# A change to a kernel

A Trainium2 kernel in raw Bass. Each change is traced through the code before it is run; then its result is given, and at the end why.

## The inputs

The reference program's inputs, by name, type and shape:

~~~text
x: float32 [1250, 512]
src: int32 [40000]
dst: int32 [40000]
edge_weight: float32 [40000]
L0_gnn_W_self: float32 [512, 512]
L0_gnn_W_neigh: float32 [512, 512]
L0_gnn_bias: float32 [512]
L0_gnn_gamma: float32 [512]
L0_gnn_beta: float32 [512]
L0_mix_Wq: float32 [512, 512]
L0_mix_bq: float32 [512]
L0_mix_Wk: float32 [512, 512]
L0_mix_bk: float32 [512]
L0_mix_Wv: float32 [512, 512]
L0_mix_bv: float32 [512]
L0_mix_Wo: float32 [512, 512]
L0_mix_bo: float32 [512]
L0_mix_W1: float32 [512, 256]
L0_mix_b1: float32 [256]
L0_mix_W2: float32 [256, 512]
L0_mix_b2: float32 [512]
L0_mix_g1: float32 [512]
L0_mix_be1: float32 [512]
L0_mix_g2: float32 [512]
L0_mix_be2: float32 [512]
L0_ffn_Wg: float32 [512, 16]
L0_ffn_bg: float32 [16]
L0_ffn_We: float32 [16, 512, 512]
L0_ffn_be: float32 [16, 512]
L1_gnn_W_conv: float32 [512, 128]
L1_gnn_b_conv: float32 [128]
L1_gnn_W_lin: float32 [128, 512]
L1_gnn_b_lin: float32 [512]
L1_mix_Wq: float32 [512, 512]
L1_mix_bq: float32 [512]
L1_mix_Wk: float32 [512, 512]
L1_mix_bk: float32 [512]
L1_mix_Wv: float32 [512, 512]
L1_mix_bv: float32 [512]
L1_mix_Wo: float32 [512, 512]
L1_mix_bo: float32 [512]
L1_mix_temperature: float32 [1]
L1_ffn_ln_g: float32 [512]
L1_ffn_ln_b: float32 [512]
L1_ffn_w_r: float32 [8, 512]
L1_ffn_b_r: float32 [8]
L1_ffn_W1: float32 [8, 512, 2048]
L1_ffn_b1: float32 [8, 2048]
L1_ffn_W2: float32 [8, 2048, 512]
L1_ffn_b2: float32 [8, 512]
~~~

## The kernel

This version passes the check below. Parts that the changes do not touch are left out, as marked.

~~~python
from contextlib import ExitStack, contextmanager
import concourse.bass as bass
from concourse import mybir
ALU = mybir.AluOpType
ACT = mybir.ActivationFunctionType
F32 = mybir.dt.float32
# ... lines 7 to 12 stand in the diff
KD = D // P
NODES = 1250
NT = 125
T = NODES // NT
HEADS, DH = 8, 64
LN_EPS = 1e-5
FLOW_EPS = 1e-6
EDGES = 40000
EP = EDGES // NT
BUCKET = 32
NB = -(-NODES // BUCKET)
GROUP = 512
NG = (EDGES + NB * (GROUP - 1)) // GROUP
NG += NG % 2
CHUNKS = GROUP // P
# ... lines 28 to 33 stand in the diff
GCN = 128
FULL_TILES = 2 * NODES // P
SLOT_TILES = (2 * NODES + EXPERTS * (P - 1)) // P
class Steps:
    def __init__(self, engine, semaphore):
        self.engine, self.semaphore = engine, semaphore
        self.before, self.done, self.round, self.per_round = 0, 0, None, 0
    def count(self):
        if self.round is None:
            return self.before + self.done
        return self.round * self.per_round + (self.before + self.done)
    def step(self, instruction):
        instruction.then_inc(self.semaphore, 1)
        self.done += 1
    def settle(self):
        self.engine.wait_ge(self.semaphore, self.count())
    def link(self, instruction):
        self.step(instruction)
        self.settle()
    @contextmanager
    def rounds(self, n, per_round):
        self.before, self.done = self.before + self.done, 0
        with self.engine.Fori(0, n) as j:
            self.round, self.per_round = j, per_round
            yield j
            assert self.done == per_round, (self.done, per_round)
        self.before, self.done, self.round = self.before + n * per_round, 0, None
def staggered(steps, per_round, first, second, third, n=T, ways=2):
# ... lines 62 to 67 left out
    rounds = (n - 3) // ways
# ... lines 69 to 82 left out
def is_tile(t, n):
    return isinstance(t, int) and t == n
def tile(a, t):
    return a[0:NT, t, :] if isinstance(t, int) else a[0:NT, bass.ds(t, 1), :].squeeze(1)
# ... lines 87 to 92 left out
class Memory:
    def __init__(self, nc, stack, prefix=""):
        self.nc, self.stack, self.prefix, self.numbers = nc, stack, prefix, []
        if prefix:
            stack.callback(self.clear)
    def sb(self, name, shape, dtype=F32):
        return self.stack.enter_context(self.nc.sbuf_tensor(self.prefix + name, shape, dtype))
    def psum(self, name, shape, dtype=F32):
        return self.stack.enter_context(self.nc.psum_tensor(self.prefix + name, shape, dtype))
    def sem(self, name):
        semaphore = self.stack.enter_context(self.nc.semaphore(self.prefix + name))
        self.numbers.append(semaphore.num)
        return semaphore
    def clear(self):
        first = self.numbers[0]
        for i, number in enumerate(self.numbers):
            if i + 1 == len(self.numbers) or self.numbers[i + 1] != number + 1:
                self.nc.gpsimd.sem_clear(range(first, number + 1))
                first = self.numbers[min(i + 1, len(self.numbers) - 1)]
class Norm:
    def __init__(self, m, name):
        self.stats = m.sb(name + "_stats", [P, T, 6])
        self.mean, self.diff, self.var, self.std, self.rstd = (
            m.sb(f"{name}_{n}", [P, T]) for n in ("mean", "diff", "var", "std", "rstd"))
        self.var_ready = m.sem(name + "_var_ready")
        self.std_ready = m.sem(name + "_std_ready")
# ... lines 119 to 147 left out
        std, var = (a[0:NT, :] if t is None else column(a, t) for a in (self.std, self.var))
        nc.scalar.activation(std, var, ACT.Sqrt).then_inc(self.std_ready, 1)
# ... lines 150 to 293 stand in the diff
        self.x, self.xn = m.sb("x_rows", [P, T, D]), m.sb("xn_rows", [P, T, D])
        self.ones, self.ident = m.sb("ones", [P, P]), m.sb("ident", [P, P])
        self.before, self.iota = m.sb("before", [P, P]), m.sb("iota", [P, ONE_HOT])
        self.records = m.sb("records", [P, EP, 4])
        self.edge_slot = m.sb("edge_slot", [P, EP], U32)
        self.slots, self.gates = m.sb("slots", [P, 2, T], U32), m.sb("gates", [P, 2, T])
        self.dinv = m.sb("dinv", [P, T])
        self.group_offset = m.sb("group_offset", [1, NG], I32)
        self.x_loaded = m.sem("x_loaded")
# ... lines 303 to 308 stand in the diff
def load_matrix(sp, buffer, matrix, arrived):
    sp.dma_start(buffer[:], matrix.rearrange("(k p) n -> p k n", p=P)).then_inc(arrived, 16)
def load_row(sp, buffer, vector, arrived):
    sp.dma_start(buffer[:], vector.partition_broadcast(P)).then_inc(arrived, 16)
def flow_attention(nc, A, g):
    with ExitStack() as stack:
        m = Memory(nc, stack, "fa_")
        w = {n: m.sb(n, [P, KD, D]) for n in ("Wq", "Wk", "Wv", "Wo")}
# ... lines 317 to 323 stand in the diff
        turned = m.sb("turned", [P, 2, KD, NT])
        hidden = m.sb("hidden", [P, 2, 2, NT])
        sink, source = m.sb("sink", [P, T, HEADS]), m.sb("source", [P, T, HEADS])
        to_sink, to_source = m.sb("to_sink", [P, T, HEADS]), m.sb("to_source", [P, T, HEADS])
        share, e_sum = m.sb("share", [P, T, HEADS]), m.sb("e_sum", [P, HEADS])
# ... lines 329 to 338 stand in the diff
                 "d_in d_turned d_ready d_done d_out f_in f_turned f_ready h_done h_ready f_done f_out chain")
        s = {n: m.sem(n) for n in names.split()}
        block = stack.enter_context(nc.Block())
        def out(ps, t_rows=NT):
# ... lines 343 to 348 stand in the diff
                load_row(sp, rows[n], A["L0_mix_" + n], s["weights"])
            load_matrix(sp, w["Wo"], A["L0_mix_Wo"], s["weights"])
# ... lines 351 to 369 stand in the diff
            with c.rounds(T // 2, 2) as j:
                for u in range(2):
                    t = j * 2 + u
                    c.step(n1.apply(nc, tile(g.xn, t), tile(g.x, t), t))
# ... lines 374 to 377 left out
            def prepare(t, u):
# ... lines 379 to 381 left out
                v.tensor_tensor(work[r, u, :], work[r, u, :], rows["be1"][r, :], ALU.add).then_inc(s["in_ready"], 1)
            def add_biases(t, u):
                for name, ps, to in (("q", ps_a, q), ("k", ps_b, k), ("v", ps_c, v_)):
                    dve.wait_ge(s[name + "_done"], t + (3 if name == "v" else 1))
# ... lines 386 to 392 stand in the diff
                        t = j * 2 + u
                        for buf, a, b_, to in ((work, q, k_sum, sink_to), (work2, k, q_sum, source_to)):
                            c.step(v.scalar_tensor_tensor(buf[r, u, :], tile(a, t), FLOW_EPS, b_[r, :], ALU.add, ALU.mult))
# ... lines 396 to 434 left out
            c.step(v.memset(kv_t[:], 0.0))
            dve.wait_ge(s["kv_done"], 1)
# ... lines 437 to 443 stand in the diff
            def scale_q(t, u):
                dve.wait_ge(s["d_turned"], t + 1)
                v.tensor_tensor(heads(work[r, u, :]), heads(tile(q, t)), over_head(tile(sink, t)),
                                ALU.mult).then_inc(s["d_in"], 1)
            def attended(t, u):
                dve.wait_ge(s["d_done"], t + 3)
                c.link(v.tensor_tensor(work2[r, u, :], out(ps_b), rows["bo"][r, :], ALU.add))
                v.tensor_tensor(tile(v_, t), work2[r, u, :], tile(g.xn, t), ALU.add).then_inc(s["d_out"], 1)
# ... lines 452 to 455 left out
            def prepare_ff(t, u):
# ... lines 457 to 459 left out
                v.tensor_tensor(work[r, u, :], work[r, u, :], rows["be2"][r, :], ALU.add).then_inc(s["f_in"], 1)
            def add_up(t, u):
                c.link(v.tensor_tensor(work2[r, u, :], tile(v_, t), rows["b2"][r, :], ALU.add))
                dve.wait_ge(s["f_done"], t + 3)
                v.tensor_tensor(work2[r, u, :], work2[r, u, :], ps_c[r, :], ALU.add).then_inc(s["f_out"], 1)
                dve.wait_ge(s["f_out"], t + 2)
                c.step(v.tensor_tensor(tile(g.x, t), tile(g.x, t), work2[r, u, :], ALU.add))
            staggered(c, 8, prepare_ff, nothing, add_up)
# ... lines 468 to 473 stand in the diff
                act.wait_ge(done, t + 3)
                act.wait_ge(used, t + 1)
                nc.scalar.copy(turned[:, u].rearrange("p k n -> p (k n)"), ps_t[:, u, 0:KD * NT]).then_inc(ready, 1)
            def evacuate(t, u):
                copy_turned(s["turned_out"], s["turned_ready"], s["v_done"], t, u)
            def sigmoids(t, u):
                for name, to in (("q", q), ("k", k)):
                    act.wait_ge(s[name + "_out"], t + 2)
                    nc.scalar.activation(tile(to, t), tile(to, t), ACT.Sigmoid).then_inc(s[name + "_ready"], 1)
# ... lines 483 to 485 left out
            nc.scalar.activation(to_sink[0:NT], to_sink[0:NT], ACT.Sigmoid).then_inc(s["exponent"], 1)
# ... lines 487 to 493 stand in the diff
                copy_turned(s["f_turned"], s["f_ready"], s["h_done"], t, u)
            def gelu(t, u):
                act.wait_ge(s["h_done"], t + 3)
                act.wait_ge(s["f_done"], t + 1)
                nc.scalar.activation(hidden[:, u, 0, :], ps_a[:, 0:NT], ACT.Gelu, bias=b1[:, 0:1]).then_inc(s["h_ready"], 1)
                nc.scalar.activation(hidden[:, u, 1, :], ps_b[:, 0:NT], ACT.Gelu, bias=b1[:, 1:2]).then_inc(s["h_ready"], 1)
            staggered(a, 0, evacuate_ff, gelu, nothing)
        @block.tensor
        def _(pe):
# ... lines 503 to 506 left out
            pe.sem_inc(s["v_out"], 1)
# ... lines 508 to 513 stand in the diff
            def turn(ready, done, source):
# ... lines 515 to 525 left out
            def project(t, u):
                pe.wait_ge(s["turned_ready"], t + 1)
                for name, ps in (("q", ps_a), ("k", ps_b), ("v", ps_c)):
                    pe.wait_ge(s[name + "_out"], t + 1)
# ... lines 530 to 545 stand in the diff
                    pe.sem_inc(s["sums2_done"], 1)
# ... lines 547 to 553 stand in the diff
                                     stop=is_tile(t, T - 1), skip_group_check=True)
                last.then_inc(s["w_used"], 1)
                if is_tile(t, T - 1):
# ... lines 557 to 559 left out
            pe.wait_ge(s["kv_out"], 2)
# ... lines 561 to 567 stand in the diff
                pe.wait_ge(s["d_ready"], t + 1)
                pe.wait_ge(s["d_out"], t + 1)
                linear(ps_b, u, mixed_w).then_inc(s["d_done"], 1)
# ... lines 571 to 587 left out
def adjacency(nc, g, counts, weights):
    BUFS = 4
    POOL_ROWS = 3
    POOL_LOW = 1
    with ExitStack() as stack:
        m = Memory(nc, stack, "ad_")
        edges = m.sb("edges", [P, SLOTS_PER_P, 4])
        to = m.sb("to", [P, BUFS, CHUNKS, ONE_HOT], F32R)
        row, row_high, row_low = (m.sb(n, [P, BUFS, CHUNKS, P], F32R) for n in ("row", "row_high", "row_low"))
        row_no = m.sb("row_no", [P, BUFS, POOL_ROWS])
        ps_c, ps_w = m.psum("ps_c", [P, BUFS, 512]), m.psum("ps_w", [P, BUFS, 512])
        loaded, zeroed, columns_made, rows_made, scaled, low_scaled, used, numbered, begun, added, chain = (m.sem(n) for n in (
            "loaded", "zeroed", "columns_made", "rows_made", "scaled", "low_scaled", "used", "numbered", "begun", "added", "chain"))
        block = stack.enter_context(nc.Block())
# ... lines 602 to 609 left out
        def _(sp):
            sp.dma_start(edges[:], g.sorted_edges.rearrange("(p s) f -> p s f", p=P)).then_inc(loaded, 16)
            sp.wait_ge(loaded, 16)
        @block.gpsimd
        def _(pool):
            nc.gpsimd.memset(weights[:], 0.0).then_inc(zeroed, 1)
            pool.wait_ge(loaded, 16)
            def fetch_numbers(t, u):
                at = t * CHUNKS
# ... lines 619 to 632 left out
            pool.wait_ge(begun, NG)
        @block.vector
        def _(dve):
            v = nc.vector
            v.memset(counts[:], 0.0).then_inc(chain, 1)
            dve.wait_ge(chain, 1)
# ... lines 639 to 647 left out
            def add(t, u):
                at = dve.value_load(g.group_offset[0:1, t:t + 1] if isinstance(t, int)
# ... lines 650 to 693 left out
def graph_conv_0(nc, A, g, counts, weights):
    with ExitStack() as stack:
# ... lines 696 to 699 left out
        work, turned, around = m.sb("work", [P, 2, D]), m.sb("turned", [P, 2, KD, NT]), m.sb("around", [P, KD, 2 * NT])
# ... lines 701 to 703 left out
        ps_t = m.psum("ps_t", [P, 2, D])
# ... lines 705 to 709 left out
        block = stack.enter_context(nc.Block())
        @block.sync
        def _(sp):
            load_matrix(sp, w_self, A["L0_gnn_W_self"], s["arrived"])
            load_matrix(sp, w_neigh, A["L0_gnn_W_neigh"], s["arrived"])
            for n in rows:
                load_row(sp, rows[n], A["L0_gnn_" + n], s["arrived"])
            sp.wait_ge(s["arrived"], 16 * 5)
        @block.gpsimd
        def _(pool):
            def copy(t, u):
                pool.wait_ge(s["turned_out"], t + 1)
                nc.gpsimd.tensor_copy(work[0:NT, u, :], tile(g.xn, t)).then_inc(s["copied"], 1)
            staggered(Steps(pool, s["used"]), 0, copy, nothing, nothing)
# ... lines 724 to 742 left out
            c = Steps(dve, s["chain"])
# ... lines 744 to 754 left out
                v.tensor_tensor(tile(h, t), tile(h, t), ps_self[r, :], ALU.add).then_inc(s["taken"], 1)
# ... lines 756 to 779 left out
            pe.sem_inc(s["taken"], 1)
# ... lines 781 to 825 left out
        work, turned = m.sb("work", [P, 2, D]), m.sb("turned", [P, 2, KD, NT])
        work_y = m.sb("work_y", [P, 2, D])
        n1 = Norm(m, "n1")
        ps_t, ps_mean = m.psum("ps_t", [P, 2, D]), m.psum("ps_mean", [P, D])
# ... lines 830 to 832 left out
        block = stack.enter_context(nc.Block())
# ... lines 834 to 844 left out
        def _(pool):
            def copy(t, u):
                pool.wait_ge(s["turned_out"], t + 1)
                pool.wait_ge(s["normed"], t + 1)
                nc.gpsimd.tensor_copy(work[0:NT, u, :], tile(g.xn, t)).then_inc(s["copied"], 1)
            staggered(Steps(pool, s["used"]), 0, copy, nothing, nothing)
# ... lines 851 to 863 left out
            c = Steps(dve, s["chain"])
# ... lines 865 to 890 left out
                v.tensor_tensor(work_y[r, u, :], ps_y[r, u, :], bias[r, :], ALU.add).then_inc(s["taken"], 1)
# ... lines 892 to 932 left out
        work, turned = m.sb("work", [P, 2, D]), m.sb("turned", [P, 2, KD, NT])
        qw, kw, both = m.sb("qw", [P, 2, D]), m.sb("kw", [P, 2, D]), m.sb("both", [P, 2, D])
        around = m.sb("around", [P, 2 * NT])
        qk, q_sum, k_sum, sink, alloc, comp, scale, tmp = (
            m.sb(n, [P, T, HEADS]) for n in ("qk", "q_sum", "k_sum", "sink", "alloc", "comp", "scale", "tmp"))
        n1 = Norm(m, "n1")
        ps_t = m.psum("ps_t", [P, 2, D])
        ps_q, ps_k, ps_v = (m.psum(n, [P, D]) for n in ("ps_q", "ps_k", "ps_v"))
# ... lines 941 to 946 left out
        block = stack.enter_context(nc.Block())
# ... lines 948 to 963 left out
            c = Steps(dve, s["chain"])
# ... lines 965 to 1097 left out
FT = DFF // P
FC = DFF // D
HALF = KD * DFF
class Experts:
    def __init__(self, nc, A, stack):
        m = Memory(nc, stack, "ex_")
        self.up, self.down = A["L1_ffn_W1"], A["L1_ffn_W2"]
        self.weights = m.sb("weights", [P, 2 * 2 * HALF])
        self.b1 = m.sb("b1", [P, EXPERTS * FT])
        self.ends = m.sb("ends", [P, EXPERTS], I32)
        self.expert_of, self.buffer_of = m.sb("expert_of", [P, SLOT_TILES], I32), m.sb("buffer_of", [P, SLOT_TILES], I32)
        self.loaded = {(u, part): m.sem(f"loaded{u}_{part}") for u in range(2) for part in ("up", "down")}
    def load(self, sp, e, u):
        up, down = (w[e] if isinstance(e, int) else w[bass.ds(e, 1)].squeeze(0) for w in (self.up, self.down))
        at = 2 * u * HALF
        sp.dma_start(self.weights[:, at:at + HALF].rearrange("p (k f) -> p k f", k=KD),
                     up.rearrange("(k p) f -> p k f", p=P)).then_inc(self.loaded[u, "up"], 16)
        sp.dma_start(self.weights[:, at + HALF:at + 2 * HALF].rearrange("p (f d) -> p f d", f=FT),
                     down.rearrange("(f p) d -> p f d", p=P)).then_inc(self.loaded[u, "down"], 16)
# ... lines 1117 to 1122 left out
        work, turned = m.sb("work", [P, 2, D]), m.sb("turned", [P, 2, KD, NT])
# ... lines 1124 to 1127 left out
        in_tiles, ends, first_slot = (m.sb(n, [P, EXPERTS]) for n in ("in_tiles", "ends", "first_slot"))
        in_tiles_i = m.sb("in_tiles_i", [P, EXPERTS], I32)
        before_tile = m.sb("before_tile", [P, T + 1, EXPERTS])
        past = m.sb("past", [P, SLOT_TILES, EXPERTS])
# ... lines 1132 to 1134 left out
        ps_t = m.psum("ps_t", [P, 2, D])
# ... lines 1136 to 1140 left out
        block = stack.enter_context(nc.Block())
# ... lines 1142 to 1154 left out
            def copy(t, u):
                pool.wait_ge(s["turned_out"], t + 1)
                pool.wait_ge(s["normed"], t + 1)
                nc.gpsimd.tensor_copy(work[0:NT, u, :], tile(g.xn, t)).then_inc(s["in_ready"], 1)
# ... lines 1159 to 1169 left out
            c = Steps(dve, s["chain"])
# ... lines 1171 to 1289 left out
def expert_tiles(nc, g, x):
    with ExitStack() as stack:
        m = Memory(nc, stack, "et_")
        turned, hidden_t = m.sb("turned", [P, KD, P]), m.sb("hidden_t", [P, FT, P])
        rows_in, y = g.xn[:, 0, :], g.xn[:, 1, :]
        ps_t, ps_y = m.psum("ps_t", [P, D]), m.psum("ps_y", [P, D])
# ... lines 1296 to 1298 left out
        block = stack.enter_context(nc.Block())
# ... lines 1300 to 1312 left out
        def _(sp):
            with sp.Fori(0, EXPERTS // 2 - 1) as j:
                for u in range(2):
                    last_tile = sp.value_load(x.ends[0:1, bass.ds(j * 2 + u, 1)], min_val=0, max_val=SLOT_TILES)
                    sp.wait_ge(s["tiles_done"], last_tile + 1)
                    x.load(sp, j * 2 + (u + 2), u)
        @block.gpsimd
        def _(pool):
            for e in range(EXPERTS):
                for part in ("up", "down"):
                    pool.wait_ge(x.loaded[e % 2, part], 16 * (e // 2 + 1))
                    pool.sem_inc(s["weights_ready"], 1)
            pool.wait_ge(s["weights_ready"], 2 * EXPERTS)
# ... lines 1326 to 1337 left out
        def _(act):
# ... lines 1339 to 1344 left out
            with used_tiles(act) as t:
# ... lines 1346 to 1356 left out
                act.dma_start(out_rows[bass.ds(t, 1)].squeeze(0), y).then_inc(s["y_stored"], 16)
# ... lines 1358 to 1363 left out
        def _(pe):
# ... lines 1365 to 1374 left out
            with used_tiles(pe) as t:
                e = entry(pe, x.expert_of, t, EXPERTS - 1)
                buffer = entry(pe, x.buffer_of, t, 1)
                pe.wait_ge(s["rows_ready"], t + 1)
                pe.wait_ge(s["weights_ready"], e * 2 + 1)
                for u in range(2):
                    with pe.If(buffer == u):
                        for f in range(FC):
                            pe.wait_ge(s["hidden_ready"], t * FC + (f + 1))
                            for i in range(KD):
                                for k in range(KD):
                                    at = 2 * u * HALF + k * DFF + (f * KD + i) * P
# ... lines 1387 to 1399 left out
def gather_experts(nc, A, g):
    with ExitStack() as stack:
        m = Memory(nc, stack, "ge_")
        y = m.sb("y", [P, 2, T, D])
        half, summed, stored = m.sem("half"), m.sem("summed"), m.sem("stored")
        block = stack.enter_context(nc.Block())
        @block.gpsimd
        def _(pool):
            for t in range(T):
                for n in range(2):
                    nc.gpsimd.indirect_dma_start(
                        y[0:NT, n, t, :], None, g.slot_out,
                        bass.IndirectOffsetOnAxis(ap=g.slots[0:NT, n, t:t + 1], axis=0)).then_inc(g.gathered[t], 16)
        @block.vector
        def _(dve):
            for t in range(T):
                dve.wait_ge(g.gathered[t], 32)
                for n, done in ((0, half), (1, summed)):
                    nc.vector.scalar_tensor_tensor(g.x[0:NT, t, :], y[0:NT, n, t, :], g.gates[0:NT, n, t:t + 1],
                                                   g.x[0:NT, t, :], ALU.mult, ALU.add).then_inc(done, 1)
                    dve.wait_ge(done, t + 1)
        @block.sync
        def _(sp):
            for t in range(T):
                sp.wait_ge(summed, t + 1)
                sp.dma_start(A["out"][t * NT:(t + 1) * NT], g.x[0:NT, t, :]).then_inc(stored, 16)
            sp.wait_ge(stored, 16 * T)
# ... lines 1427 to 1433 stand in the diff
            with ExitStack() as first:
                counts = Memory(nc, first).sb("edge_counts", [P, T, DST])
                adjacency(nc, g, counts, weights)
# ... lines 1437 to 1444 left out
def kernel(**inputs):
# ... lines 1446 to 1450 left out
    arrays, A = {}, {}
    for name, a in inputs.items():
# ... lines 1453 to 1457 left out
        A[name] = nc.dram_tensor(name, a.shape, _mybir.dt.from_np(a.dtype), kind="ExternalInput").ap()
    A["out"] = nc.dram_tensor("out", (NODES, D), F32, kind="ExternalOutput").ap()
# ... lines 1460 to 1462 left out
~~~

## The check

Each version is built for the chip and then run in the instruction-level simulator with its race detector on. The run must end, and the outputs must be finite and agree with the reference within bounds. A version can fail by a data race, a semaphore race, a deadlock, NaN or inf, wrong values, a read of memory that it has not written, or a refusal by the build. The simulator fills memory that was never written with NaN and refuses most reads of bytes that still belong to an earlier tile. The race detector takes semaphore waits and drains, with what follows from them, as order. Queue order serves between TensorE's matmuls and transposes, except in the row-tile case below; on another engine it does not order a compute instruction's write after an earlier compute instruction's read, whatever the distance. It also counts as data races, when nothing orders them, two engines on one PSUM bank and 32-partition quadrant, reads included; two matmuls from different row tiles of one tiling mode into one bank and quadrant; and two Pool instructions in which different Q7 cores both read or both write the same 16 partitions, the cores being counted from each operand's start partition. A wait on an engine's compute instruction covers its earlier compute instructions. Most reads of SBUF or PSUM bytes last written under another tensor's name are refused, padding included.

## Change 1, to the kernel above

~~~diff
--- before.py
+++ after.py
@@ -7,6 +7,7 @@
 F32R = mybir.dt.float32r
 I32 = mybir.dt.int32
 U32 = mybir.dt.uint32
+BF16 = mybir.dt.bfloat16
 AX_X = mybir.AxisListType.X
 P = 128
 D = 512
@@ -28,6 +29,10 @@
 SLOTS_PER_P = NG * CHUNKS
 ONE_HOT = T * BUCKET
 DST = NB * BUCKET
+SECTION = 40
+SECTIONS = EP // SECTION
+BANKS = 4
+BANK = SECTION // BANKS
 EXPERTS_0 = 16
 EXPERTS = 8
 DFF = 2048
@@ -150,144 +155,165 @@
     def apply(self, nc, out, x, t):
         return nc.vector.tensor_scalar(out, x, column(self.mean, t), column(self.rstd, t),
                                        ALU.subtract, ALU.mult)
-def edge_positions(nc, A, g):
-    with ExitStack() as stack:
-        m = Memory(nc, stack, "ep_")
-        src_i, dst_i = m.sb("src_i", [P, EP], I32), m.sb("dst_i", [P, EP], I32)
-        weight = m.sb("weight", [P, EP])
-        bucket_i, low_i = m.sb("bucket_i", [P, EP], I32), m.sb("low_i", [P, EP], I32)
-        bucket, low, block, rank = (m.sb(n, [P, EP]) for n in ("bucket", "low", "block", "rank"))
-        high_r = m.sb("high_r", [P, EP], F32R)
-        bucket_no, in_buckets = m.sb("bucket_no", [P, NB]), m.sb("in_buckets", [P, 8, EP])
-        ones_e = m.sb("ones_e", [P, EP])
-        counts, totals_f, groups_f, ends = (m.sb(n, [P, NB]) for n in ("counts", "totals_f", "groups_f", "ends"))
-        totals_i = m.sb("totals_i", [P, NB], I32)
-        first_rank, ones_b = m.sb("first_rank", [P, NB]), m.sb("ones_b", [P, NB])
-        member, running, placed = m.sb("member", [P, 2, EP]), m.sb("running", [P, 2, EP]), m.sb("placed", [P, 2, EP])
-        before = m.sb("before", [P, P])
-        group_no, past = m.sb("group_no", [P, 2]), m.sb("past", [P, 2, NB])
-        group_bucket = m.sb("group_bucket", [P, 2])
-        fill, zeros = m.sb("fill", [P, SLOTS_PER_P, 4]), m.sb("zeros", [P, D])
-        ps_before, ps_total = m.psum("ps_before", [P, NB]), m.psum("ps_total", [P, NB])
-        ps_table = m.psum("ps_table", [P, 2 * NG // 2])
-        loaded = m.sem("loaded")
-        made, table_ready = m.sem("made"), m.sem("table_ready")
-        counted, summed, chain = m.sem("counted"), m.sem("summed"), m.sem("chain")
-        filled = m.sem("filled")
-        half = NG // 2
-        block_ctx = stack.enter_context(nc.Block())
-        @block_ctx.sync
-        def _(sp):
-            sp.dma_start(dst_i[0:NT, :], A["dst"].rearrange("(p e) -> p e", e=EP)).then_inc(loaded, 16)
-            sp.dma_start(src_i[0:NT, :], A["src"].rearrange("(p e) -> p e", e=EP)).then_inc(loaded, 16)
-            sp.dma_start(weight[0:NT, :], A["edge_weight"].rearrange("(p e) -> p e", e=EP)).then_inc(loaded, 16)
-            sp.dma_start(g.x[0:NT], A["x"].rearrange("(t p) d -> p t d", p=NT)).then_inc(g.x_loaded, 16)
-            sp.wait_ge(made, 7)
-            sp.dma_start(g.sorted_edges.rearrange("(p s) f -> p s f", p=P), fill[:]).then_inc(filled, 16)
-            sp.dma_start(g.slot_rows.rearrange("(n p) d -> p n d", p=P),
-                         zeros[:].unsqueeze(1).broadcast_to([P, g.slot_tiles, D])).then_inc(filled, 16)
-            unsure = SLOT_TILES - FULL_TILES
-            sp.dma_start(g.slot_out[FULL_TILES * P:].rearrange("(n p) d -> p n d", p=P),
-                         zeros[:].unsqueeze(1).broadcast_to([P, unsure, D])).then_inc(filled, 16)
-            sp.wait_ge(filled, 48)
-            sp.wait_ge(g.x_loaded, 16)
-        @block_ctx.gpsimd
-        def _(pool):
-            nc.gpsimd.memset(g.ones[:], 1.0).then_inc(made, 1)
-            nc.gpsimd.memset(g.ident[:], 0.0).then_inc(made, 1)
-            nc.gpsimd.iota(bucket_no[:], pattern=[[1, NB]], base=0, channel_multiplier=0,
-                           allow_small_or_imprecise_dtypes=True).then_inc(made, 1)
-            nc.gpsimd.memset(fill[:], -1.0).then_inc(made, 1)
-            nc.gpsimd.memset(zeros[:], 0.0).then_inc(made, 1)
-            pool.wait_ge(made, 2)
-            nc.gpsimd.affine_select(out=g.ident[:], in_=g.ident[:], compare_op=ALU.not_equal, fill=1.0, base=0,
-                                    pattern=[[-1, P]], channel_multiplier=1).then_inc(made, 1)
-            nc.gpsimd.affine_select(out=before[:], in_=g.ones[:], compare_op=ALU.is_gt, fill=0.0, base=0,
-                                    pattern=[[1, P]], channel_multiplier=-1).then_inc(made, 1)
-            nc.gpsimd.affine_select(out=g.before[:], in_=g.ones[:], compare_op=ALU.is_gt, fill=0.0, base=0,
-                                    pattern=[[1, P]], channel_multiplier=-1).then_inc(made, 1)
-            nc.gpsimd.iota(g.iota[:], pattern=[[1, ONE_HOT]], base=0, channel_multiplier=0,
-                           allow_small_or_imprecise_dtypes=True).then_inc(made, 1)
-            nc.gpsimd.iota(group_no[:], pattern=[[half, 2]], base=0, channel_multiplier=1,
-                           allow_small_or_imprecise_dtypes=True).then_inc(made, 1)
-            pool.wait_ge(made, 10)
-        @block_ctx.vector
-        def _(dve):
-            c = Steps(dve, chain)
-            r = slice(0, NT)
-            v = nc.vector
-            dve.wait_ge(loaded, 48)
-            c.step(v.memset(ones_e[:], 1.0))
-            c.step(v.memset(ones_b[:], 1.0))
-            c.step(v.memset(block[:], 0.0))
-            c.step(v.memset(rank[:], -1.0))
-            c.step(v.tensor_scalar(bucket_i[r, :], dst_i[r, :], 5, None, ALU.logical_shift_right))
-            c.link(v.tensor_scalar(low_i[r, :], dst_i[r, :], BUCKET - 1, None, ALU.bitwise_and))
-            c.link(v.tensor_copy(bucket[r, :], bucket_i[r, :]))
-            dve.wait_ge(made, 10)
-            for b in range(0, NB, 8):
-                c.link(v.tensor_tensor(in_buckets[r], bucket[r, :].unsqueeze(1).broadcast_to([NT, 8, EP]),
-                                       bucket_no[r, b:b + 8].unsqueeze(2).broadcast_to([NT, 8, EP]), ALU.is_equal))
-                if b == NB - 8:
-                    v.reduce_sum(counts[r, b:b + 8], in_buckets[r], AX_X).then_inc(counted, 1)
-                else:
-                    c.link(v.reduce_sum(counts[r, b:b + 8], in_buckets[r], AX_X))
-            src_f = placed[r, 0, :]
-            c.step(v.tensor_copy(low[r, :], low_i[r, :]))
-            c.link(v.tensor_copy(src_f, src_i[r, :]))
-            for n in range(1, T):
-                c.link(v.scalar_tensor_tensor(block[r, :], src_f, float(NT * n), block[r, :], ALU.is_ge, ALU.add))
-            c.step(v.scalar_tensor_tensor(g.records[r, :, 0], block[r, :], -float(NT), src_f, ALU.mult, ALU.add))
-            c.step(v.scalar_tensor_tensor(g.records[r, :, 1], block[r, :], float(BUCKET), low[r, :], ALU.mult, ALU.add))
-            c.link(v.tensor_copy(high_r[r, :], weight[r, :]))
-            c.step(v.tensor_copy(g.records[r, :, 2], high_r[r, :]))
-            c.link(v.tensor_tensor(g.records[r, :, 3], weight[r, :], high_r[r, :], ALU.subtract))
-            dve.wait_ge(summed, 2)
-            c.link(v.tensor_scalar(totals_f[r, :], ps_total[r, :], float(GROUP - 1), None, ALU.add))
-            c.link(v.tensor_copy(totals_i[r, :], totals_f[r, :]))
-            c.link(v.tensor_scalar(totals_i[r, :], totals_i[r, :], 9, None, ALU.logical_shift_right))
-            c.link(v.tensor_copy(groups_f[r, :], totals_i[r, :]))
-            c.link(v.tensor_tensor_scan(ends[r, :], ones_b[r, :], groups_f[r, :], 0.0, ALU.mult, ALU.add))
-            c.link(v.tensor_tensor(first_rank[r, :], ends[r, :], groups_f[r, :], ALU.subtract))
-            c.link(v.scalar_tensor_tensor(first_rank[r, :], first_rank[r, :], float(GROUP), ps_before[r, :],
-                                          ALU.mult, ALU.add))
-            for h in range(2):
-                c.link(v.tensor_scalar(past[0:half, h, :], ends[0:half, :], group_no[0:half, h:h + 1], None, ALU.is_le))
-            c.link(v.reduce_sum(group_bucket[0:half, :], past[0:half], AX_X))
-            v.tensor_scalar(group_bucket[0:half, :], group_bucket[0:half, :], float(NB - 1), float(BUCKET),
-                            ALU.min, ALU.mult).then_inc(table_ready, 1)
-            with c.rounds(NB // 2, 8) as j:
-                for u in range(2):
-                    c.step(v.tensor_scalar(member[r, u, :], bucket[r, :], bucket_no[r, bass.ds(j * 2 + u, 1)], None,
-                                           ALU.is_equal))
-                c.settle()
-                for u in range(2):
-                    c.step(v.tensor_tensor_scan(running[r, u, :], ones_e[r, :], member[r, u, :],
-                                                first_rank[r, bass.ds(j * 2 + u, 1)], ALU.mult, ALU.add))
-                c.settle()
-                for u in range(2):
-                    c.step(v.tensor_tensor(placed[r, u, :], running[r, u, :], member[r, u, :], ALU.mult))
-                c.settle()
-                for u in range(2):
-                    c.link(v.tensor_tensor(rank[r, :], rank[r, :], placed[r, u, :], ALU.add))
-            c.link(v.tensor_copy(dst_i[r, :], rank[r, :]))
-            c.step(v.tensor_scalar(low_i[r, :], dst_i[r, :], P - 1, None, ALU.bitwise_and))
-            c.link(v.tensor_scalar(bucket_i[r, :], dst_i[r, :], 7, None, ALU.logical_shift_right))
-            c.link(v.scalar_tensor_tensor(g.edge_slot[r, :], low_i[r, :], float(SLOTS_PER_P), bucket_i[r, :],
-                                          ALU.mult, ALU.add))
-            dve.wait_ge(summed, 3)
-            c.link(v.tensor_copy(g.group_offset[0:1, :], ps_table[0:1, :]))
-        @block_ctx.tensor
-        def _(pe):
-            pe.wait_ge(made, 10)
-            pe.wait_ge(counted, 1)
-            pe.matmul(ps_before[0:NT, :], before[0:NT, 0:NT], counts[0:NT, :], start=True, stop=True).then_inc(summed, 1)
-            pe.matmul(ps_total[0:NT, :], g.ones[0:NT, 0:NT], counts[0:NT, :], start=True, stop=True).then_inc(summed, 1)
-            pe.wait_ge(table_ready, 1)
-            for h in range(2):
-                last = pe.matmul(ps_table[0:1, h * half:(h + 1) * half], group_bucket[0:half, h:h + 1],
-                                 g.ident[0:half, 0:half], start=True, stop=True)
-            last.then_inc(summed, 1)
+class Positions:
+    def __init__(self, nc, m, qkv, work, work2, turned, mixed_w, k_sum, q_sum, kv_t, banks):
+        flat = qkv[:].rearrange("p a t d -> p (a t d)")
+        half = NB * EP // 2
+        self.hot = flat[:, 0:half].bitcast(BF16).rearrange("p (b e) -> p b e", b=NB)
+        self.base_row = flat[0:2, half:2 * half].bitcast(BF16).rearrange("p (b e) -> p b e", b=NB)
+        self.chosen = flat[:, 2 * half:2 * half + NB * SECTION].rearrange("p (j b e) -> p j b e", j=BANKS, b=NB)
+        pieces = []
+        for buffer in (work[:].rearrange("p u d -> p (u d)"), work2[:].rearrange("p u d -> p (u d)"),
+                       turned[:].rearrange("p u k n -> p (u k n)")):
+            pieces += [buffer[:, i * EP:(i + 1) * EP] for i in range(3)]
+        self.src_i, self.dst_i, self.bucket_i, self.low_i = (p.bitcast(I32) for p in pieces[:4])
+        self.weight, self.low, self.block, self.src_f, self.rank = pieces[4:9]
+        self.fill = mixed_w[:].rearrange("p k d -> p (k d)")[:, 0:SLOTS_PER_P * 4].rearrange("p (s f) -> p s f", f=4)
+        self.high_r = m.sb("high_r", [P, EP], F32R)
+        self.bucket = m.sb("bucket", [P, EP], BF16)
+        self.before, self.ones = m.sb("before_h", [P, P], BF16), m.sb("ones_h", [P, P], BF16)
+        self.zeros = m.sb("zeros", [P, D])
+        self.ones_e, self.ends, self.base = self.rank[0:NB], k_sum[0:NB, 0:EP], q_sum[0:NB, 0:EP]
+        self.base_i = kv_t[0:NB].rearrange("p k n -> p (k n)")[:, 0:EP].bitcast(I32)
+        self.base_h = m.sb("base_h", [NB, 2, EP], BF16)
+        self.groups, self.groups_i, self.first, self.last = (
+            m.sb("groups", [NB, 1]), m.sb("groups_i", [NB, 1], I32), m.sb("first", [NB, 1]), m.sb("last", [NB, 1]))
+        self.past, self.table = k_sum[0:NB, EP:EP + NG], q_sum[0:1, EP:EP + NG]
+        self.slot_i = m.sb("slot_i", [P, 2, SECTION], I32)
+        self.ps = banks.rearrange("p (u j) n -> p u j n", u=2)
+        self.ps_total = banks[0:NB, 0, 0:EP]
+        self.ps_first, self.ps_table = banks[0:NB, 1, 0:1], banks[0:1, 2, 0:NG]
+        names = ("dst_loaded loaded made filled zeroed hot_made totalled grouped offset past_made tabled base_made base_stored "
+                 "base_loaded placed taken slots_made chain")
+        self.s = {n: m.sem("po_" + n) for n in names.split()}
+    def section(self, a, n, j):
+        at = n * SECTION + j * BANK
+        return a[:, :, at:at + BANK]
+    def load(self, sp, A, g):
+        s = self.s
+        sp.dma_start(self.dst_i[0:NT], A["dst"].rearrange("(p e) -> p e", e=EP)).then_inc(s["dst_loaded"], 16)
+        sp.dma_start(self.src_i[0:NT], A["src"].rearrange("(p e) -> p e", e=EP)).then_inc(s["loaded"], 16)
+        sp.dma_start(self.weight[0:NT], A["edge_weight"].rearrange("(p e) -> p e", e=EP)).then_inc(s["loaded"], 16)
+        sp.wait_ge(s["made"], 1)
+        sp.dma_start(g.sorted_edges.rearrange("(p s) f -> p s f", p=P), self.fill).then_inc(s["filled"], 16)
+        sp.dma_start(g.x[0:NT], A["x"].rearrange("(t p) d -> p t d", p=NT)).then_inc(g.x_loaded, 16)
+    def constants(self, nc, pool, g):
+        s = self.s
+        nc.gpsimd.memset(self.fill, -1.0).then_inc(s["made"], 1)
+        nc.gpsimd.memset(self.ones[:], 1.0).then_inc(s["made"], 1)
+        nc.gpsimd.memset(g.ones[:], 1.0).then_inc(s["made"], 1)
+        pool.wait_ge(s["made"], 3)
+        nc.gpsimd.affine_select(out=self.before[:], in_=self.ones[:], compare_op=ALU.is_gt, fill=0.0, base=0,
+                                pattern=[[1, P]], channel_multiplier=-1).then_inc(s["made"], 1)
+        nc.gpsimd.affine_select(out=g.before[:], in_=g.ones[:], compare_op=ALU.is_gt, fill=0.0, base=0,
+                                pattern=[[1, P]], channel_multiplier=-1).then_inc(s["made"], 1)
+        nc.gpsimd.iota(g.iota[:], pattern=[[1, ONE_HOT]], base=0, channel_multiplier=0,
+                       allow_small_or_imprecise_dtypes=True).then_inc(s["made"], 1)
+        nc.gpsimd.memset(g.ident[:], 0.0).then_inc(s["made"], 1)
+        pool.wait_ge(s["made"], 7)
+        nc.gpsimd.affine_select(out=g.ident[:], in_=g.ident[:], compare_op=ALU.not_equal, fill=1.0, base=0,
+                                pattern=[[-1, P]], channel_multiplier=1).then_inc(s["made"], 1)
+        nc.gpsimd.memset(self.zeros[:], 0.0).then_inc(s["made"], 1)
+        pool.wait_ge(s["made"], 9)
+    def scatter(self, nc, pool, g):
+        s = self.s
+        pool.wait_ge(s["filled"], 16)
+        for n in range(SECTIONS):
+            pool.wait_ge(s["slots_made"], n + 1)
+            for e in range(n * SECTION, (n + 1) * SECTION):
+                nc.gpsimd.indirect_dma_start(
+                    g.sorted_edges, bass.IndirectOffsetOnAxis(ap=g.edge_slot[0:NT, e:e + 1], axis=0),
+                    g.records[0:NT, e, :], None).then_inc(g.scattered, 16)
+        pool.wait_ge(g.scattered, 16 * EP)
+    def mark(self, nc, dve, c):
+        s, v, r = self.s, nc.vector, slice(0, NT)
+        dve.wait_ge(s["dst_loaded"], 16)
+        c.link(v.tensor_scalar(self.bucket_i[r], self.dst_i[r], 5, None, ALU.logical_shift_right))
+        c.link(v.tensor_copy(self.bucket[r], self.bucket_i[r]))
+        for b in range(NB):
+            last = v.tensor_scalar(self.hot[r, b, :], self.bucket[r], float(b), None, ALU.is_equal)
+        last.then_inc(s["hot_made"], 1)
+    def record(self, nc, dve, c, g):
+        s, v, r = self.s, nc.vector, slice(0, NT)
+        records, block, src_f = g.records, self.block, self.src_f
+        c.step(v.memset(block, 0.0))
+        c.step(v.memset(self.ones_e, 1.0))
+        c.step(v.tensor_scalar(self.low_i[r], self.dst_i[r], BUCKET - 1, None, ALU.bitwise_and))
+        dve.wait_ge(s["loaded"], 32)
+        c.step(v.tensor_copy(self.high_r[r], self.weight[r]))
+        c.link(v.tensor_copy(src_f[r], self.src_i[r]))
+        c.step(v.tensor_copy(self.low[r], self.low_i[r]))
+        c.step(v.tensor_copy(records[r, :, 2], self.high_r[r]))
+        c.step(v.tensor_tensor(records[r, :, 3], self.weight[r], self.high_r[r], ALU.subtract))
+        for n in range(1, T):
+            c.link(v.scalar_tensor_tensor(block[r], src_f[r], float(NT * n), block[r], ALU.is_ge, ALU.add))
+        c.step(v.scalar_tensor_tensor(records[r, :, 0], block[r], -float(NT), src_f[r], ALU.mult, ALU.add))
+        c.link(v.scalar_tensor_tensor(records[r, :, 1], block[r], float(BUCKET), self.low[r], ALU.mult, ALU.add))
+    def bases(self, nc, dve, c, g):
+        s, v = self.s, nc.vector
+        dve.wait_ge(s["totalled"], 1)
+        c.link(v.tensor_tensor_scan(self.ends, self.ones_e, self.ps_total, 0.0, ALU.mult, ALU.add))
+        c.link(v.tensor_scalar(self.groups[:], self.ends[:, EP - 1:EP], float(GROUP - 1), None, ALU.add))
+        c.link(v.tensor_copy(self.groups_i[:], self.groups[:]))
+        c.link(v.tensor_scalar(self.groups_i[:], self.groups_i[:], 9, None, ALU.logical_shift_right))
+        v.tensor_copy(self.groups[:], self.groups_i[:]).then_inc(s["grouped"], 1)
+        dve.wait_ge(s["offset"], 1)
+        c.step(v.tensor_tensor(self.last[:], self.ps_first, self.groups[:], ALU.add))
+        c.link(v.tensor_scalar(self.first[:], self.ps_first, float(GROUP), None, ALU.mult))
+        c.link(v.scalar_tensor_tensor(self.base, self.ends, self.first[:, 0:1], self.ps_total, ALU.add, ALU.subtract))
+        c.link(v.tensor_copy(self.base_i, self.base))
+        c.link(v.tensor_scalar(self.base_i, self.base_i, 255, None, ALU.bitwise_and))
+        c.link(v.tensor_copy(self.base_h[:, 1, :], self.base_i))
+        v.tensor_tensor(self.base_h[:, 0, :], self.base, self.base_h[:, 1, :], ALU.subtract).then_inc(s["base_made"], 1)
+        v.tensor_scalar(self.past, g.iota[0:NB, 0:NG], self.last[:, 0:1], None, ALU.is_ge).then_inc(s["past_made"], 1)
+        dve.wait_ge(s["tabled"], 1)
+        c.link(v.tensor_scalar(self.table, self.ps_table, float(NB - 1), float(BUCKET), ALU.min, ALU.mult))
+        v.tensor_copy(g.group_offset[0:1, :], self.table).then_inc(s["taken"], 2)
+    def move_bases(self, act, cell):
+        s = self.s
+        act.wait_ge(s["base_made"], 1)
+        act.dma_start(cell.rearrange("h (b e) -> b h e", b=NB), self.base_h[:]).then_inc(s["base_stored"], 16)
+        act.wait_ge(s["base_stored"], 16)
+        act.dma_start(self.base_row.rearrange("h b e -> h (b e)"), cell).then_inc(s["base_loaded"], 16)
+    def ranks(self, nc, dve, c, g):
+        s, v, r = self.s, nc.vector, slice(0, NT)
+        for n in range(SECTIONS):
+            at = slice(n * SECTION, (n + 1) * SECTION)
+            dve.wait_ge(s["placed"], n + 1)
+            hot = self.hot[r, :, at].rearrange("p b (j e) -> p j b e", j=BANKS)
+            ps = self.ps[r, n % 2, :, 0:NB * BANK].rearrange("p j (b e) -> p j b e", b=NB)
+            c.step(v.tensor_tensor(self.chosen[r], ps, hot, ALU.mult))
+            c.settle()
+            rank = self.rank[r, at]
+            v.reduce_sum(rank.rearrange("p (j e) -> p j e", j=BANKS), self.chosen[r].rearrange("p j b e -> p j e b"),
+                         AX_X).then_inc(s["taken"], 1)
+            dve.wait_ge(s["taken"], n + 3)
+            rank_i, low = self.slot_i[r, 0, :], self.slot_i[r, 1, :]
+            c.link(v.tensor_copy(rank_i, rank))
+            c.step(v.tensor_scalar(low, rank_i, P - 1, None, ALU.bitwise_and))
+            c.link(v.tensor_scalar(rank_i, rank_i, 7, None, ALU.logical_shift_right))
+            v.scalar_tensor_tensor(g.edge_slot[r, at], low, float(SLOTS_PER_P), rank_i,
+                                   ALU.mult, ALU.add).then_inc(s["slots_made"], 1)
+            dve.wait_ge(s["slots_made"], n + 1)
+    def count(self, pe, g):
+        s = self.s
+        pe.wait_ge(s["made"], 9)
+        pe.wait_ge(s["hot_made"], 1)
+        for e in range(EP):
+            last = pe.matmul(self.ps_total[:, e:e + 1], self.hot[0:NT, :, e], self.ones[0:NT, 0:1], start=True, stop=True)
+        last.then_inc(s["totalled"], 1)
+        pe.wait_ge(s["grouped"], 1)
+        pe.matmul(self.ps_first, g.before[0:NB, 0:NB], self.groups[:], start=True, stop=True).then_inc(s["offset"], 1)
+        pe.wait_ge(s["past_made"], 1)
+        pe.matmul(self.ps_table, g.ones[0:NB, 0:1], self.past, start=True, stop=True).then_inc(s["tabled"], 1)
+        pe.wait_ge(s["base_loaded"], 16)
+        for n in range(SECTIONS):
+            pe.wait_ge(s["taken"], n + 1 if n > 1 else 2)
+            for j in range(BANKS):
+                out = self.ps[0:NT, n % 2, j, 0:NB * BANK].rearrange("p (b e) -> p b e", b=NB)
+                pe.matmul(out, self.before[0:NT, 0:NT], self.section(self.hot[0:NT], n, j), start=True, stop=False)
+                last = pe.matmul(out, self.ones[0:2, 0:NT], self.section(self.base_row, n, j), start=False, stop=True)
+            last.then_inc(s["placed"], 1)
 class Shared:
     def __init__(self, nc, stack):
         m = Memory(nc, stack)
@@ -303,6 +329,7 @@
         self.scattered, self.rows_scattered = m.sem("scattered"), m.sem("rows_scattered")
         self.gathered = [m.sem(f"gathered{t}") for t in range(T)]
         self.slot_tiles = SLOT_TILES + 2
+        self.edge_base = nc.dram_tensor("edge_base", (2, NB * EP), BF16).ap()
         self.sorted_edges = nc.dram_tensor("sorted_edges", (NG * GROUP, 4), F32).ap()
         self.slot_rows = nc.dram_tensor("slot_rows", (self.slot_tiles * P, D), F32).ap()
         self.slot_out = nc.dram_tensor("slot_out", (SLOT_TILES * P, D), F32).ap()
@@ -317,7 +344,8 @@
         w1, w2 = m.sb("W1", [P, KD, 2 * P]), m.sb("W2", [P, 2, D])
         rows = {n: m.sb(n, [P, D]) for n in ("bq", "bk", "bv", "bo", "g1", "be1", "g2", "be2", "b2")}
         b1 = m.sb("b1", [P, 2])
-        q, k, v_ = (m.sb(n, [P, T, D]) for n in ("q", "k", "v"))
+        qkv = m.sb("qkv", [P, 3, T, D])
+        q, k, v_ = (qkv[:, i] for i in range(3))
         k_sum, q_sum = m.sb("k_sum", [P, D]), m.sb("q_sum", [P, D])
         work = m.sb("work", [P, 2, D])
         work2 = m.sb("work2", [P, 2, D])
@@ -329,10 +357,11 @@
         kv_t = m.sb("kv_t", [P, KD, P])
         mixed_w = m.sb("mixed_w", [P, KD, D])
         n1, n2, n3 = Norm(m, "n1"), Norm(m, "n2"), Norm(m, "n3")
-        ps_t = m.psum("ps_t", [P, 2, D])
-        ps_a, ps_b, ps_c = (m.psum(n, [P, D]) for n in ("ps_a", "ps_b", "ps_c"))
-        ps_k, ps_q = m.psum("ps_k", [P, D]), m.psum("ps_q", [P, D])
-        ps_e = m.psum("ps_e", [P, HEADS])
+        banks = m.psum("banks", [P, 8, D])
+        ps_t = banks[:, 0:2, :]
+        ps_a, ps_b, ps_c, ps_k, ps_q = (banks[:, i, :] for i in range(2, 7))
+        ps_e = banks[:, 7, 0:HEADS]
+        positions = Positions(nc, m, qkv, work, work2, turned, mixed_w, k_sum, q_sum, kv_t, banks[:])
         names = ("weights in_ready turned_out turned_ready q_done k_done v_done q_out k_out v_out q_ready k_ready "
                  "sums_done sums_out scaled_ready scaled_used sums2_done sums2_out allocated exponent clipped "
                  "w_ready w_used kv_done kv_out mix_done mix_out x1_ready "
@@ -343,6 +372,7 @@
             return ps[0:NT, :]
         @block.sync
         def _(sp):
+            positions.load(sp, A, g)
             for n in ("Wq", "Wk", "Wv"):
                 load_matrix(sp, w[n], A["L0_mix_" + n], s["weights"])
             for n in ("g1", "be1", "bq", "bk", "bv", "g2", "be2", "bo", "b2"):
@@ -351,19 +381,28 @@
             load_matrix(sp, w1, A["L0_mix_W1"], s["weights"])
             load_matrix(sp, w2, A["L0_mix_W2"], s["weights"])
             sp.dma_start(b1[:], A["L0_mix_b1"].rearrange("(k p) -> p k", p=P), allow_slow_non_contiguous=True).then_inc(s["weights"], 16)
+            sp.wait_ge(positions.s["made"], 9)
+            sp.dma_start(g.slot_rows.rearrange("(n p) d -> p n d", p=P),
+                         positions.zeros[:].unsqueeze(1).broadcast_to([P, g.slot_tiles, D])).then_inc(positions.s["zeroed"], 16)
+            unsure = SLOT_TILES - FULL_TILES
+            sp.dma_start(g.slot_out[FULL_TILES * P:].rearrange("(n p) d -> p n d", p=P),
+                         positions.zeros[:].unsqueeze(1).broadcast_to([P, unsure, D])).then_inc(positions.s["zeroed"], 16)
             sp.wait_ge(s["weights"], 16 * 16)
+            sp.wait_ge(positions.s["zeroed"], 32)
+            sp.wait_ge(g.x_loaded, 16)
         @block.gpsimd
         def _(pool):
-            for e in range(EP):
-                nc.gpsimd.indirect_dma_start(
-                    g.sorted_edges, bass.IndirectOffsetOnAxis(ap=g.edge_slot[0:NT, e:e + 1], axis=0),
-                    g.records[0:NT, e, :], None).then_inc(g.scattered, 16)
-            pool.wait_ge(g.scattered, 16 * EP)
+            positions.constants(nc, pool, g)
+            positions.scatter(nc, pool, g)
         @block.vector
         def _(dve):
             v = nc.vector
             c = Steps(dve, s["chain"])
             r = slice(0, NT)
+            positions.mark(nc, dve, c)
+            positions.record(nc, dve, c, g)
+            positions.bases(nc, dve, c, g)
+            positions.ranks(nc, dve, c, g)
             dve.wait_ge(g.x_loaded, 16)
             n1.all_stats(nc, c, g.x)
             n1.variance(nc, c)
@@ -386,7 +425,7 @@
                     v.tensor_tensor(tile(to, t), out(ps), rows["b" + name][r, :], ALU.add).then_inc(s[name + "_out"], 1)
             staggered(c, 4, prepare, add_biases, nothing)
             def softened(ps, to):
-                c.step(v.tensor_scalar(to[:], ps[:], FLOW_EPS, None, ALU.add))
+                c.step(v.tensor_scalar(to[:], ps, FLOW_EPS, None, ALU.add))
             def dots(sink_to, source_to):
                 with c.rounds(T // 2, 8) as j:
                     for u in range(2):
@@ -437,7 +476,7 @@
             c.link(v.reciprocal(e_sum[r, :], ps_e[r, :]))
             c.link(v.tensor_scalar(e_sum[r, :], e_sum[r, :], float(NODES), None, ALU.mult))
             c.step(v.tensor_tensor(sink[r], sink[r], e_sum[r, :].unsqueeze(1).broadcast_to([NT, T, HEADS]), ALU.mult))
-            kv = ps_a[:].rearrange("p (k n) -> p k n", k=KD)
+            kv = ps_a.rearrange("p (k n) -> p k n", k=KD)
             v.tensor_copy(kv_t[0:DH, :, 0:DH], kv[0:DH, :, 0:DH]).then_inc(s["kv_out"], 1)
             v.tensor_copy(kv_t[DH:P, :, DH:P], kv[DH:P, :, DH:P]).then_inc(s["kv_out"], 1)
             c.settle()
@@ -468,6 +507,7 @@
             c.settle()
         @block.scalar
         def _(act):
+            positions.move_bases(act, g.edge_base)
             n1.root(nc, act)
             n2.root(nc, act)
             def copy_turned(done, ready, used, t, u):
@@ -487,7 +527,7 @@
             nc.scalar.activation(share[0:NT], to_source[0:NT], ACT.Exp).then_inc(s["exponent"], 1)
             for i in range(KD):
                 act.wait_ge(s["mix_done"], i + 1)
-                nc.scalar.copy(mixed_w[:, i, :], (ps_b, ps_c)[i % 2][:]).then_inc(s["mix_out"], 1)
+                nc.scalar.copy(mixed_w[:, i, :], (ps_b, ps_c)[i % 2]).then_inc(s["mix_out"], 1)
             staggered(a, 0, lambda t, u: copy_turned(s["d_turned"], s["d_ready"], s["d_done"], t, u), nothing, nothing)
             n3.root(nc, act)
             def evacuate_ff(t, u):
@@ -508,6 +548,7 @@
             pe.sem_inc(s["d_out"], 1)
             pe.sem_inc(s["f_out"], 1)
             pe.sem_inc(s["h_ready"], 2)
+            positions.count(pe, g)
             pe.wait_ge(s["weights"], 16 * 16)
             b = Steps(pe, s["allocated"])
             ones = g.ones[0:NT, :]
@@ -530,16 +571,16 @@
                     linear(ps, u, w["W" + name]).then_inc(s[name + "_done"], 1)
             def add_sums(t, u):
                 pe.wait_ge(s["q_ready"], t + 1)
-                pe.matmul(ps_q[:], ones, tile(q, t), start=is_tile(t, 0), stop=is_tile(t, T - 1))
+                pe.matmul(ps_q, ones, tile(q, t), start=is_tile(t, 0), stop=is_tile(t, T - 1))
                 pe.wait_ge(s["k_ready"], t + 1)
-                last = pe.matmul(ps_k[:], ones, tile(k, t), start=is_tile(t, 0), stop=is_tile(t, T - 1))
+                last = pe.matmul(ps_k, ones, tile(k, t), start=is_tile(t, 0), stop=is_tile(t, T - 1))
                 if is_tile(t, T - 1):
                     last.then_inc(s["sums_done"], 1)
             staggered(b, 0, turn(s["in_ready"], s["turned_out"], work), project, add_sums)
             def add_scaled(t, u):
                 pe.wait_ge(s["scaled_ready"], t * 2 + 2)
-                pe.matmul(ps_q[:], ones, work[0:NT, u, :], start=is_tile(t, 0), stop=is_tile(t, T - 1))
-                pe.matmul(ps_k[:], ones, work2[0:NT, u, :], start=is_tile(t, 0),
+                pe.matmul(ps_q, ones, work[0:NT, u, :], start=is_tile(t, 0), stop=is_tile(t, T - 1))
+                pe.matmul(ps_k, ones, work2[0:NT, u, :], start=is_tile(t, 0),
                           stop=is_tile(t, T - 1)).then_inc(s["scaled_used"], 1)
                 if is_tile(t, T - 1):
                     pe.wait_ge(s["scaled_used"], T + 2)
@@ -547,7 +588,7 @@
             staggered(b, 0, nothing, add_scaled, nothing)
             def products(t, u):
                 pe.wait_ge(s["w_ready"], t + 1)
-                pe.matmul(ps_e[:], ones, tile(share, t), start=is_tile(t, 0), stop=is_tile(t, T - 1))
+                pe.matmul(ps_e, ones, tile(share, t), start=is_tile(t, 0), stop=is_tile(t, T - 1))
                 for i in range(KD):
                     last = pe.matmul(ps_a[:, i * P:(i + 1) * P], work[0:NT, u, i * P:(i + 1) * P],
                                      tile(k, t)[:, i * P:(i + 1) * P], start=is_tile(t, 0) and i == 0,
@@ -561,7 +602,7 @@
             for i in range(KD):
                 if i >= 2:
                     pe.wait_ge(s["mix_out"], i - 1)
-                pe.matmul((ps_b, ps_c)[i % 2][:], kv_t[:, i, :], w["Wo"][:, i, :], start=True,
+                pe.matmul((ps_b, ps_c)[i % 2], kv_t[:, i, :], w["Wo"][:, i, :], start=True,
                           stop=True).then_inc(s["mix_done"], 1)
             pe.wait_ge(s["mix_out"], KD)
             def attend(t, u):
@@ -1427,7 +1468,6 @@
 def program(nc, A):
     with ExitStack() as stack:
         g = Shared(nc, stack)
-        edge_positions(nc, A, g)
         flow_attention(nc, A, g)
         with ExitStack() as graph:
             weights = Memory(nc, graph).sb("edge_weights", [P, T, DST])
~~~

### Trace

1. Hunks in order.
 - Imports and constants: BF16; SECTION=40, SECTIONS=320/40=8, BANKS=4, BANK=10.
 - `edge_positions` is removed with its block. `Positions` is added: views in qkv, work, work2, turned, mixed_w, k_sum, q_sum, kv_t and banks, plus small tensors and 18 semaphores `po_*`.
 - `Shared`: DRAM `edge_base` (2, 12800) BF16.
 - `flow_attention`: q, k, v become slices of `qkv`, and all PSUM becomes `banks` [P, 8, 512].
 - SP: `positions.load`, zero stores, waits for zeroed 32 and x_loaded.
 - Pool: constants and scatter. DVE: mark, record, bases, ranks before the norm. ACT: `move_bases`. PE: `count`.
 - Remaining lines drop `[:]` on views. `program` drops the `edge_positions` call.

2. Sizes. NB=40, NG=60440//512=118, SLOTS_PER_P=472. qkv has 15360 words per partition: hot 0..6400, base_row 6400..12800, chosen 12800..14400. Three pieces of 320 take 960 words of work (1024), work2 (1024) and turned (1000). fill takes 1888 of the 2048 words in mixed_w. past and table end at 438 of 512. Every view fits and none overlaps another that is live.

3. SBUF, in bytes per partition. Weights, W1, W2 and rows: 32768+4096+4096+18432+8=59400. qkv 61440; sums 4096; work and work2 8192; turned 4000; hidden 2000; head arrays 1632; kv_t and mixed_w 10240; norms 1320. Subtotal 152320. New tensors: 1280+640+512+2048+1280+320 plus four tiny ones, about 6200. Shared: 40960+1536+1280+5120+1280+about 700=50876. Total about 209400, against about 208 KiB. It fits by some 3.5 KB, which small padding does not use up. PSUM is exactly eight banks.

4. Operands. `pe.matmul` shapes: `ps_total[:, e:e+1]` is [40,1] from hot [125,40] and ones [125,1], both BF16. The section matmuls write 40*10=400 fp32 columns, inside one bank. `ps_first` and `ps_table` use fp32 on both sides. DVE reads PSUM for one tensor input only in `chosen = ps * hot` and in the scan. In `bases`, `scalar_tensor_tensor(base, ends, first, ps_total)` has one PSUM tensor too. Patterns have at most three free dims. Pool compute operands are all SBUF. No refusal is visible.

5. Does BF16 lose values? base goes up to about 60416. Its low part is `& 255` and its high part is a multiple of 256 with factor at most 236, so eight significant bits hold each. The fp32 PSUM sum is exact. hot and before are 0 or 1. Values close.

6. Do the PE and DVE trips match? `taken` gets 2 in `bases`. PE n=0 and n=1 wait 2; n=2 waits 3, which round 0 gives; n=7 waits 8, which round 5 gives, the last reader of the same four banks. DVE round n waits `placed` n+1, then `taken` n+3 = 2+(n+1). Banks 0-3 and 4-7 alternate, so no collision. ps_total in bank 0, ps_first in bank 1 and ps_table in bank 2 are all read before `taken` reaches 2. No cycle: base_made, base_stored, base_loaded, placed, slots_made run forward.

7. `mark` and `record`. hot is written by 40 instructions, the last giving hot_made; a wait on it covers the earlier ones. `bucket_i` and `bucket` are linked. `low` reads low_i after the link on src_f settles; records column 2 reads high_r after the same link. The block loop links every trip. `ones_e` is settled by those links before the scan, and rank overwrites it after the scan's own link.

8. `bases`. groups is written with grouped, and DVE reads it after offset, which PE gives after waiting grouped. last is a step, but the next link settles it. base_i and base_h half 1 are linked before base_h half 0. The ACT store waits base_made, and the load waits base_stored. DRAM order is closed.

9. `ranks`, the slot arithmetic, first trip n=0. `c.link(v.tensor_copy(rank_i, rank))` writes slot_i[r,0] and settles. Then `c.step(v.tensor_scalar(low, rank_i, P - 1, None, ALU.bitwise_and))` reads slot_i[r,0], incrementing chain without a wait. The next instruction is `c.link(v.tensor_scalar(rank_i, rank_i, 7, None, ALU.logical_shift_right))`, which writes slot_i[r,0] in place. Does a wait stand between them? `step` only does then_inc; the wait in `link` is placed after the shift. So the write of 40 int32 words per partition follows an unfinished read of the same words with only queue order on VectorE. The check does not count that as order for a write after an earlier read on this engine.

10. Could a different wait cover that pair? The last waits before the read are `taken` n+3 and the settle of the copy; neither counts the `& 127` instruction. The removed code wrote `low_i` and `bucket_i` both from `dst_i`, with no in-place overwrite, so it had no such pair. The same pair occurs in all eight trips. slot_i across trips is closed by `dve.wait_ge(s["slots_made"], n + 1)`.

11. fill. The SP store reads mixed_w and increments filled, which only Pool waits on in the printed lines. ACT later writes mixed_w after mix_done. PE's wait on weights covers later DMAs of SP, and the Trainium skill's page "DMA: Bandwidth & Descriptors" says completion is not FIFO per issuing engine. Pool passes filled on to no printed ACT or PE wait. This is a second probable unordered pair, far apart in time.

12. Other reuse. work and turned are rewritten by the projection, and work2 later by DVE, only after DVE has settled its last reads. base_row and hot under q, k, v were last read by PE with placed, which DVE waited for, and by DVE with taken. zeros is a separate tensor, and SP waits zeroed 32.

13. Weighing. No space or operand refusal, deadlock or wrong value is found. The in-place shift of rank_i after an unsettled read is present on every schedule, and mixed_w adds a later one. The expected failure is a data race reported on slot_i in the first section.

Verdict before the run: it fails with a data race (chance of passing: 7 in 100).

### Result

The version passed the check. It also gave the right result on a Trainium2 chip.

## Why change 1 passed

A near version failed with a semaphore race:

~~~text
SemaphoreRace: SP (I-75) increments semaphore 122:fa_po_filled from 16 to 32 and is not ordered after Pool (I-97)'s wait for it >= 16, which can be met by SP (I-56) (incremented it to 16) and also by this update: on hardware the wait may pass after either.
~~~

From that version to this one:

~~~diff
--- before.py
+++ after.py
@@ -184,5 +184,5 @@
         self.ps_total = banks[0:NB, 0, 0:EP]
         self.ps_first, self.ps_table = banks[0:NB, 1, 0:1], banks[0:1, 2, 0:NG]
-        names = ("dst_loaded loaded made filled hot_made totalled grouped offset past_made tabled base_made base_stored "
+        names = ("dst_loaded loaded made filled zeroed hot_made totalled grouped offset past_made tabled base_made base_stored "
                  "base_loaded placed taken slots_made chain")
         self.s = {n: m.sem("po_" + n) for n in names.split()}
@@ -384,10 +384,10 @@
             sp.wait_ge(positions.s["made"], 9)
             sp.dma_start(g.slot_rows.rearrange("(n p) d -> p n d", p=P),
-                         positions.zeros[:].unsqueeze(1).broadcast_to([P, g.slot_tiles, D])).then_inc(positions.s["filled"], 16)
+                         positions.zeros[:].unsqueeze(1).broadcast_to([P, g.slot_tiles, D])).then_inc(positions.s["zeroed"], 16)
             unsure = SLOT_TILES - FULL_TILES
             sp.dma_start(g.slot_out[FULL_TILES * P:].rearrange("(n p) d -> p n d", p=P),
-                         positions.zeros[:].unsqueeze(1).broadcast_to([P, unsure, D])).then_inc(positions.s["filled"], 16)
+                         positions.zeros[:].unsqueeze(1).broadcast_to([P, unsure, D])).then_inc(positions.s["zeroed"], 16)
             sp.wait_ge(s["weights"], 16 * 16)
-            sp.wait_ge(positions.s["filled"], 48)
+            sp.wait_ge(positions.s["zeroed"], 32)
             sp.wait_ge(g.x_loaded, 16)
         @block.gpsimd
~~~

The easiest break was the wait in `scatter`, `pool.wait_ge(s["filled"], 16)`. It must mean that the -1 records of `self.fill` have landed in `g.sorted_edges`; otherwise the fill could overwrite scattered edges. Only one DMA increments `filled`, so 16 has one meaning. The later stores from `positions.zeros` increment `zeroed`, and `sp.wait_ge(positions.s["zeroed"], 32)` asks for their full total.

In the near version those stores also incremented `filled`. SP (I-75), likely the `slot_rows` store, took it from 16 to 32 with no order after Pool (I-97)'s wait or after the fill's increment that the wait counts. The message states the rule: the wait could be met by either update. The DMA skill page gives the chip mechanism: engines post their +1s independently, so two DMAs in flight on one semaphore can fill the count before the first has landed.

The fill's late read of `mixed_w` is also covered on the chip. The weight matrices follow on SP, PE takes `pe.wait_ge(s["weights"], 16 * 16)`, and ACT writes `mixed_w` only after `mix_done`. That page says a later descriptor's completion in one engine's queue guarantees that earlier ones have finished reading. That the detector uses this same path is likely, not shown.

The trace in hindsight. Step 9 made the forecast wrong. It rightly read that `c.step(v.tensor_scalar(low, rank_i, P - 1, None, ALU.bitwise_and))` has no wait before the in-place shift, and the check's wording supports a race there. The run reported none and the chip result was right; the printed lines do not explain the detector's silence, so why this pair was accepted stays open. Step 13's expected data race report on slot_i was too sure.

Step 11 took "completion is not FIFO" as enough for a race on `mixed_w`. It assumed that reads are as unordered as writes, which the same page denies within one queue of one engine. The fill and the `load_matrix` copies after it each span 128 partitions, so each uses all 16 engines. The passing version has both places, and neither was reported.

Step 11 named the fill store as incrementing `filled`, but no step checked that nothing else does, and that is where the near version failed. The printed `then_inc` lines show one fill increment there and two stores on `zeroed`. Step 3's byte sum and step 6's counts hold.

To carry over. When bulk DMAs move into a block where another engine waits on a partial total, list every increment of that semaphore and check that each one that the wait does not count is ordered after the wait or after the increments that it counts. For a source buffer reused after a DMA, separate finished reading from finished writing.
